# A change to a kernel

A Trainium2 kernel in Tile for eight cores. Each change is traced through the code before it is run; then its result is given, and at the end why.

## The inputs

From the reference program:

~~~python
kernel_name = 'mk_macaron_d1_jaxref_r4_713f3a'
~~~

The reference program's inputs, by name, type and shape, before any split over the cores:

~~~text
L0_attn_x: bfloat16 [8, 512, 256]
L0_attn_Wqkv: bfloat16 [4, 768, 256]
L0_attn_bqkv: bfloat16 [4, 768]
L0_attn_Wo: bfloat16 [4, 256, 256]
L0_attn_bo: bfloat16 [4, 256]
L0_ffn_Wc: bfloat16 [256, 32, 4]
L0_ffn_bc: bfloat16 [32, 4]
L0_ffn_W1: bfloat16 [32, 4, 256, 32]
L0_ffn_b1: bfloat16 [32, 4, 32]
L0_ffn_W2: bfloat16 [32, 4, 256, 32]
L0_ffn_b2: bfloat16 [32, 4, 256]
~~~

## The kernel

This version passes the check below.

~~~python
from contextlib import ExitStack
from concourse import mybir
from concourse.masks import make_identity
from concourse.libnrt import PhysicalAddress, logical_to_physical_core_id
from concourse.replica_groups import get_dma_mask_from_physical
CH = ("core_a", "core_b", "hbm")
BF = mybir.dt.bfloat16
F32 = mybir.dt.float32
ALU = mybir.AluOpType
ACTF = mybir.ActivationFunctionType
AX = mybir.AxisListType
ENG = mybir.EngineType
def input_shard_spec():
    return {
        "L0_attn_x": (CH, None, None),
        "L0_ffn_W1": (CH, None, None, None),
        "L0_ffn_W2": (CH, None, None, None),
        "L0_attn_Wqkv": (("core_a", "core_b"), "hbm", None),
        "L0_attn_Wo": (("core_a", "core_b"), "hbm", None),
    }
def kernel(tc, ins, outs):
    nc = tc.nc
    x = ins["L0_attn_x"]
    out = outs[0]
    with (
        tc.sbuf_pool(name="per", bufs=1) as per,
        tc.sbuf_pool(name="wk", bufs=2) as wk,
        tc.psum_pool(name="ps", bufs=1) as ps,
    ):
        turn = {"A": 0, "B": 0}
        ring = {"A": ("S", "T"), "B": ("Q", "C", "K", "C")}
        nbuf = {"S": 2, "T": 2, "C": 2, "Q": 1, "K": 1}
        def bank(tag, dt=F32, shape=None):
            shape = shape or ([128, 512] if dt == F32 else [128, 1024])
            if tag in turn:
                r = ring[tag]
                t = r[turn[tag] % len(r)]
                turn[tag] += 1
                tag = t
            return ps.tile(shape, dt, name="bk" + tag, tag=tag, bufs=nbuf[tag])
        pid = nc.sync.partition_id()
        w1s = per.tile([128, 16, 64], BF, name="w1s")
        xb = per.tile([128, 4, 256], BF, name="xb")
        wc = per.tile([128, 2, 128], BF, name="wc")
        w2s = per.tile([128, 4, 8, 32], BF, name="w2s")
        tieL = per.tile([128, 128], BF, name="tieL")
        was = per.tile([128, 4, 256], BF, name="was")
        b1 = per.tile([128, 128], BF, name="b1")
        b2 = per.tile([128, 256], BF, name="b2")
        bqkv = per.tile([128, 768], BF, name="bqkv")
        bo = per.tile([128, 256], BF, name="bo")
        nc.vector.memset(tieL[:], 0.0)
        nc.vector.memset(tieL[0:3, :], 1.0)
        nc.vector.memset(bqkv[:], 0.0)
        with tc.manual_schedule(engines={ENG.SP, ENG.Activation}):
            nc.sync.dma_start(out=w1s[:], in_=ins["L0_ffn_W1"][:, :, :, :].rearrange("e s (p h) f -> p (e s) (h f)", h=2))
            nc.scalar.dma_start(out=xb[:], in_=x[0].rearrange("(k p) d -> p k d", p=128))
            nc.sync.dma_start(out=wc[:], in_=ins["L0_ffn_Wc"][:, :, :].rearrange("(h p) e s -> p h (e s)", p=128))
            nc.scalar.dma_start(out=w2s[:].rearrange("p e q f -> p e (q f)"), in_=ins["L0_ffn_W2"][:, :, :, :].rearrange("e s (p q) f -> (s p) e (q f)", q=8))
            nc.sync.dma_start(out=tieL[0:1, :], in_=ins["L0_ffn_bc"][:, :].rearrange("e s -> (e s)").unsqueeze(0))
            nc.sync.dma_start(out=bqkv[0:4, :], in_=ins["L0_attn_bqkv"][:, :])
            nc.sync.dma_start(out=b1[:], in_=ins["L0_ffn_b1"][:, :, :].rearrange("e s f -> e (s f)").unsqueeze(0).to_broadcast([4, 32, 128]))
            nc.sync.dma_start(out=b2[:], in_=ins["L0_ffn_b2"][:, :, :].rearrange("e s d -> (e s) d"))
        order = tc.manual_schedule(engines={ENG.PE, ENG.DVE, ENG.Activation, ENG.Pool})
        order.__enter__()
        W1 = per.tile([128, 8, 1024], BF, name="W1")
        W2 = [per.tile([128, 8, 512], BF, name=f"W2{h}") for h in range(2)]
        WQ = per.tile([128, 8, 768], BF, name="WQ")
        WO = per.tile([128, 8, 256], BF, name="WO")
        ident = per.tile([128, 128], BF, name="ident")
        warm = per.tile([1, 1], F32, name="warm")
        nc.vector.memset(warm[:], 0.0)
        nc.scalar.activation(warm[:], warm[:], ACTF.Exp)
        mhalf = per.tile([128, 2], F32, name="mhalf")
        nc.vector.memset(mhalf[:], -0.5)
        tieF = per.tile([3, 32], F32, name="tieF")
        tieV = per.tile([3, 32], F32, name="tieV")
        tieH = per.tile([3, 32], BF, name="tieH")
        tieR = per.tile([128, 32], BF, name="tieR")
        masks = per.tile([128, 2], F32, name="masks")
        auxm = per.tile([128, 2], F32, name="auxm")
        ablk = [per.tile([128, 32, 4, 8], BF, name=f"ablk{a}") for a in range(2)]
        dmask = per.tile([128, 32], BF, name="dmask")
        sel = per.tile([128, 32, 4], BF, name="sel")
        bvD = per.tile([128, 2, 4, 128], BF, name="bvD")
        b2p = per.tile([128, 256], BF, name="b2p")
        bop = per.tile([128, 256], BF, name="bop")
        mpads = [per.tile([128, 2, 272], BF, name=f"mpad{j}") for j in range(4)]
        vps = [per.tile([128, 16, 17], BF, name=f"vp{j}") for j in range(4)]
        x1 = per.tile([128, 4, 256], F32, name="x1")
        x2 = per.tile([128, 4, 256], F32, name="x2")
        x1h = per.tile([128, 4, 256], BF, name="x1h")
        x1l = per.tile([128, 4, 256], BF, name="x1l")
        bof = per.tile([128, 256], F32, name="bof")
        ident2 = per.tile([128, 128], BF, name="ident2")
        xaT = per.tile([128, 2, 4, 128], BF, name="xaT")
        oTs = [per.tile([128, 2, 128], BF, name=f"oT{i}") for i in range(3)]
        oTp = per.tile([128, 2, 128, 4], BF, name="oTp")
        yTs = per.tile([128, 2, 128, 4], BF, name="yTs")
        ym = [per.tile([128, 256], BF, name=f"ym{j}") for j in range(4)]
        ys = [per.tile([128, 8, 256], BF, name=f"ys{j}") for j in range(4)]
        lns = {}
        def ln_t(v, k):
            st = wk.tile([128, 6], F32, name="st", tag="st", bufs=4)
            nc.vector.bn_stats(st[:], v)
            lns["t", k] = st
        def ln_pair(k, eps=1e-5):
            mv = wk.tile([128, 2, 2], F32, name="mvp", tag="mvp", bufs=2)
            for j in range(2):
                nc.vector.bn_aggr(mv[:, j], lns["t", k + j][:])
            ve = wk.tile([128, 2], F32, name="vep", tag="vep", bufs=2)
            nc.vector.tensor_scalar(ve[:], mv[:, :, 1], eps, None, ALU.add)
            rs = wk.tile([128, 2], F32, name="rsp", tag="rsp", bufs=2)
            nc.gpsimd.tensor_tensor(rs[:], ve[:], mhalf[:], ALU.pow)
            for j in range(2):
                lns["m", k + j], lns["r", k + j] = mv[:, j], rs[:, j:j + 1]
        def ln_a(v, o, k):
            nm = wk.tile([128, 1], F32, name="nm", tag="nm", bufs=4)
            nc.vector.scalar_tensor_tensor(nm[:], lns["m", k][:, 0:1], -1.0, lns["r", k], ALU.mult, ALU.mult)
            nc.scalar.activation(o, v, ACTF.Identity, bias=nm[:], scale=lns["r", k])
        def ln_p(v, o, k):
            nc.vector.tensor_scalar(o, v, lns["m", k][:, 0:1], lns["r", k], ALU.subtract, ALU.mult)
        def transposed(xn, k):
            pt = bank("S", BF, [128, 2, 128])
            for h in range(2):
                nc.tensor.transpose(pt[:, h, :], xn[:, k, h * 128:(h + 1) * 128], ident[:])
            return pt
        xn1 = wk.tile([128, 4, 256], BF, name="xn", tag="xn")
        make_identity(nc, ident[:])
        nc.gpsimd.iota(tieF[:], pattern=[[1, 32]], base=0, channel_multiplier=0, allow_small_or_imprecise_dtypes=True)
        nc.vector.memset(dmask[:], 0.0)
        for s in range(4):
            nc.vector.memset(dmask[32 * s:32 * s + 32, 8 * s:8 * s + 8], 1.0)
        nc.vector.tensor_scalar(ident2[:], ident[:], 2.0, None, ALU.mult)
        nc.vector.tensor_scalar(tieV[:], tieF[:], 1e-6 / 31.0, None, ALU.mult)
        nc.vector.tensor_copy(tieH[:], tieV[:])
        nc.vector.memset(tieR[:], 0.0)
        nc.vector.tensor_sub(tieR[0:3, :], tieV[:], tieH[:])
        nc.vector.tensor_copy(tieR[0:2, :], tieH[0:2, :])
        nc.vector.memset(tieR[0:1, :], 1.0)
        idv = ident[:].rearrange("p (r q c) -> p q r c", r=4, q=2)
        for q in range(2):
            nc.vector.tensor_reduce(masks[:, q:q + 1], idv[:, q], AX.XY, ALU.add)
            nc.vector.tensor_reduce(auxm[:, q:q + 1], idv[:, 1 - q, :, 0:1], AX.XY, ALU.add)
        nc.vector.tensor_copy(sel[:], ident[:, 0:4].unsqueeze(1).to_broadcast([128, 32, 4]))
        for a in range(2):
            nc.gpsimd.memset(ablk[a][:, 16:32], 0.0)
        w1m = per.tile([128, 4, 2, 4, 32], BF, name="w1m")
        nc.vector.tensor_copy(w1m[:].rearrange("p e h s f -> p e s h f"),
                              w1s[:].rearrange("p (e s) (h f) -> p e s h f", s=4, h=2))
        W1v = W1[:].rearrange("p r (e h q) -> p (r e) h q", e=4, h=2)
        WQv = WQ[:].rearrange("p r (c h q) -> p r c h q", c=3, h=2)
        WOv = WO[:].rearrange("p r (h q) -> p r h q", h=2)
        stack = ExitStack()
        cc = stack.enter_context(tc.collective(replica_groups=[list(range(8))],
                                               shared_outs=[W1[:], W2[0][:], W2[1][:], WQ[:], WO[:]], sems=5))
        def send(j, dst, src):
            inc = cc.remote_dma_broadcast_einops(dst[:], src, remote_sem=cc.sems[j], repeat="R p f -> S p R f")
            return lambda: cc.wait_inc(cc.sems[j], inc, acquire=[dst[:]])
        arrive = send(0, W1, w1m[:].rearrange("p a b c d -> p (a b c d)"))
        arrive()
        w2m = [per.tile([128, 4, 128], BF, name=f"w2m{h}") for h in range(2)]
        def flip_w2(h):
            nc.vector.transpose(out=w2m[h][:], in_=w2s[:, :, 4 * h:4 * h + 4, :].rearrange("p e q f -> p e (q f)"))
        ln_t(xb[:, 0, :], 0)
        ln_t(xb[:, 1, :], 1)
        ln_pair(0)
        ln_t(xb[:, 2, :], 2)
        ln_t(xb[:, 3, :], 3)
        ln_p(xb[:, 0, :], xn1[:, 0, :], 0)
        ln_pair(2)
        ln_p(xb[:, 1, :], xn1[:, 1, :], 1)
        flip_w2(0)
        ln_p(xb[:, 2, :], xn1[:, 2, :], 2)
        ln_p(xb[:, 3, :], xn1[:, 3, :], 3)
        flip_w2(1)
        def send_w2():
            waits = [send(1 + h, W2[h], w2m[h][:].rearrange("p a b -> p (a b)")) for h in range(2)]
            for w in waits:
                w()
            late = [(was[:, 0:3, :], ins["L0_attn_Wqkv"][0].rearrange("(c p) d -> p c d", p=128), was[0:1, 0, 0:1]),
                    (was[:, 3, :], ins["L0_attn_Wo"][0], was[0:1, 3, 0:1]),
                    (bo[:], ins["L0_attn_bo"][:, :].unsqueeze(0).to_broadcast([32, 4, 256]), bo[0:1, 0:1])]
            for d, i, t in late:
                nc.gpsimd.memset(t, 0.0)
            for d, i, t in late:
                nc.sync.dma_start(out=d, in_=i)
            nc.gpsimd.memset(bvD[:], 0.0)
            nc.gpsimd.tensor_copy(b2p[:].rearrange("p (c b) -> p b c", c=8), b2[:].rearrange("p (b c) -> p b c", c=8))
            for j in range(4):
                nc.gpsimd.memset(mpads[j][:], 0.0)
                nc.gpsimd.memset(vps[j][:], 1.0)
            nc.gpsimd.memset(oTp[:], 0.0)
            nc.gpsimd.memset(yTs[:], 0.0)
        def bias_constants():
            pb = bank("A", BF, [128, 2, 4])
            for j in range(2):
                nc.tensor.transpose(pb[:, j, :], bqkv[0:4, (4 + j) * 128:(5 + j) * 128], ident[0:4, 0:4])
            for i in range(4):
                nc.vector.tensor_copy(bvD[:, :, i, i::32], pb[:, 0:2, i:i + 1].to_broadcast([128, 2, 4]))
        def send_wa():
            nc.gpsimd.tensor_scalar(bo[:], bo[:], 0.25, 0.0, ALU.mult, ALU.add)
            pt = bank("A", BF)
            for c in range(4):
                for h in range(2):
                    nc.tensor.transpose(pt[:, (c * 2 + h) * 128:(c * 2 + h + 1) * 128],
                                        was[:, c, h * 128:(h + 1) * 128], ident[:])
            waits = []
            quarter = lambda o, i: nc.scalar.activation(o, i, ACTF.Identity, scale=0.25)
            for j, dst, a, b, copy in ((3, WQ, 0, 768, nc.vector.tensor_copy), (4, WO, 768, 1024, quarter)):
                wam = per.tile([128, b - a], BF, name=f"wam{j}")
                copy(wam[:], pt[:, a:b])
                waits.append(send(j, dst, wam[:]))
            for w in waits:
                w()
            stack.close()
        def fill(tag, n, cold=False):
            b = bank(tag)
            for _ in range(n):
                nc.tensor.matmul(b[:], ident[:], (bqkv[:, 0:512] if cold else W1[:, 0, 0:512]), start=True, stop=True)
        def ffn(src, dst, xn, pre=None, post=None):
            permT = wk.tile([128, 512], BF, name="permT", tag="permT")
            perm = wk.tile([128, 4, 128], BF, name="perm", tag="perm")
            G = [wk.tile([128, 2, 128, 8], BF, name="G", tag="G", bufs=2) for _ in range(2)]
            wb, gb, xnT, ib = {}, {}, {}, {}
            def turn(k):
                wb[k] = bank("C" if pre and k > 1 else "AB"[k // 2])
                pt = wb[k][:, 0:128].bitcast(BF)
                for h in range(2):
                    nc.tensor.transpose(pt[:, h * 128:(h + 1) * 128], xn[:, k, h * 128:(h + 1) * 128], ident[:])
                nc.tensor.matmul(wb[k][:, 128:256].rearrange("p (n t) -> p n t", t=32), tieL[:],
                                 tieR[:].unsqueeze(1).to_broadcast([128, 4, 32]), start=True, stop=False)
                xnT[k] = wk.tile([128, 2, 128], BF, name="xnT", tag="xnT", bufs=4)
                nc.scalar.copy(xnT[k][:].rearrange("p h t -> p (h t)"), pt)
            def logits(k):
                lg = wb[k][:, 128:256].rearrange("p (n t) -> p n t", t=32)
                for h in range(2):
                    nc.tensor.matmul(lg, wc[:, h, :], xnT[k][:, h, :], start=False, stop=(h == 1))
            def pick(*ks):
                mx = {k: wk.tile([128, 4], F32, name="mx", tag="mx", bufs=4) for k in ks}
                lg = {k: wb[k][:, 128:256].rearrange("p (n t) -> p n t", t=32) for k in ks}
                for k in ks:
                    nc.vector.tensor_reduce(mx[k][:], lg[k], AX.X, ALU.max)
                for k in ks:
                    nc.vector.tensor_tensor(permT[:, 128 * k:128 * k + 128].rearrange("p (n t) -> p n t", t=32), lg[k],
                                            mx[k][:].unsqueeze(2).to_broadcast([128, 4, 32]), ALU.is_equal)
            def choose(k):
                pp = wb[k][:, 256:320].bitcast(BF)
                nc.tensor.transpose(pp, permT[:, k * 128:(k + 1) * 128], ident[:])
                nc.scalar.copy(perm[:, k, :], pp)
            def gather(a):
                gb[a] = [bank("AB"[a], shape=[128, 2, 2, 128]) for _ in range(4)]
                for i in range(2):
                    k = 2 * a + i
                    for h in range(2):
                        for j in range(4):
                            nc.tensor.matmul(gb[a][j][:, i, h, :], xn[32 * j:32 * j + 32, k, h::2],
                                             perm[32 * j:32 * j + 32, k, :], start=True, stop=True)
            def spread(a, js=range(4)):
                for j in js:
                    o = G[a][:, :, :, j::4].rearrange("p h e k -> p k h e")
                    if j % 2:
                        nc.scalar.copy(o, gb[a][j][:])
                    else:
                        nc.vector.tensor_copy(o, gb[a][j][:])
            def bias(a):
                ib[a] = [bank("AB"[a]) for _ in range(2)]
                for eb in range(2):
                    p = 64 * a + 32 * eb
                    r = slice(p, p + 32)
                    nc.tensor.matmul(ib[a][eb][:], b1[r], ident[r, p + 16 * eb:p + 16 * eb + 16].unsqueeze(2).to_broadcast([32, 16, 32]),
                                     start=True, stop=False)
            def inner(a, eb):
                for e16 in range(16):
                    e = eb * 16 + e16
                    for h in range(2):
                        nc.tensor.matmul(ib[a][eb][:, e16 * 32:(e16 + 1) * 32], W1v[:, e, h, :],
                                         G[a][:, h, 4 * e:4 * e + 4, :].rearrange("p s n -> p (s n)"),
                                         start=False, stop=(h == 1 and e16 == 15))
                if eb:
                    iv = ib[a][eb][:].rearrange("p (e s n) -> p e s n", e=16, s=4)
                    for s in range(4):
                        nc.scalar.activation(ablk[a][32 * s:32 * s + 32, 16:32, s, :],
                                             iv[32 * s:32 * s + 32, :, s, :], ACTF.Relu)
                else:
                    nc.vector.scalar_tensor_tensor(ablk[a][:, 0:16].rearrange("p e s n -> p e (s n)"),
                                                   ib[a][eb][:].rearrange("p (e q) -> p e q", e=16), 0.0,
                                                   dmask[:].unsqueeze(1).to_broadcast([128, 16, 32]), ALU.max, ALU.mult)
            rpT, rp, sb = {}, {}, {}
            def outer(a, eb, hs=(0, 1), split=False, flip=False):
                jobs = []
                for h in hs:
                    if eb == 0:
                        rpT[a, h] = wk.tile([128, 8, 128], BF, name=f"rpT{h}", tag=f"rpT{h}", bufs=2)
                    rb = bank("AB"[a])
                    for e16 in range(16):
                        e = eb * 16 + e16
                        nc.tensor.matmul(rb[:, e16 * 32:(e16 + 1) * 32], W2[h][:, e // 4, (e % 4) * 128:(e % 4) * 128 + 128],
                                         ablk[a][:, e].rearrange("p s n -> p (s n)"), start=True, stop=True)
                    o = rpT[a, h][:, :, eb * 64:eb * 64 + 64].rearrange("p n e -> p e n")
                    i = rb[:].rearrange("p (e n) -> p e n", n=8)
                    scalar = (eb == 1) != flip if len(hs) == 1 else h
                    jobs.append((nc.scalar.copy if scalar else nc.vector.tensor_copy, o, i))
                for n in ((slice(0, 4), slice(4, 8)) if split else (slice(0, 8),)):
                    for f, o, i in jobs:
                        f(o[:, :, n], i[:, :, n])
            def back(k, hs=(0, 1)):
                a = k // 2
                if k not in rp:
                    rp[k] = wk.tile([128, 4, 256], BF, name="rp", tag="rp", bufs=4)
                for h in hs:
                    tb = bank("AB"[a], BF, [128, 512])
                    for j in range(4):
                        nc.tensor.transpose(tb[:, j * 128:(j + 1) * 128], rpT[a, h][:, 4 * (k % 2) + j, :], ident[:])
                    scalar = k % 2 if len(hs) == 1 else h
                    cp = nc.scalar.copy if scalar else nc.vector.tensor_copy
                    cp(rp[k][:, :, 128 * h:128 * h + 128], tb[:].rearrange("p (j c) -> p j c", j=4))
            def scatter(k):
                sb[k] = bank("AB"[k // 2] if pre else "TQCC"[k], shape=[128, 256])
                if not pre:
                    nc.tensor.matmul(sb[k][:].rearrange("p (c b) -> p c b", c=8), ident2[:], src[:, k, :].rearrange("p (b c) -> p c b", c=8),
                                     start=True, stop=False)
                nc.tensor.matmul(sb[k][:], permT[:, 128 * k:128 * k + 128], b2p[:], start=bool(pre), stop=False)
                for j in range(4):
                    n = 4 * k + j
                    nc.tensor.matmul(sb[k][32 * j:32 * j + 32, :], permT[:, 32 * n:32 * n + 32], rp[k][:, j, :],
                                     start=False, stop=True)
            def add(k):
                nc.vector.scalar_tensor_tensor(dst(k).rearrange("p (b c) -> p b c", c=8), sb[k][:].rearrange("p (c b) -> p b c", c=8), 0.5,
                                               src[:, k, :].rearrange("p (b c) -> p b c", c=8), ALU.mult, ALU.add)
            if pre:
                us, keep, refill = pre
                for k in range(2):
                    ln_t(us[k], k)
                keep(0)
                ln_pair(0)
                for k in range(2, 4):
                    ln_t(us[k], k)
                keep(1)
                ln_pair(2)
                ln_a(src[:, 1, :], xn[:, 1, :], 1)
                ln_p(src[:, 0, :], xn[:, 0, :], 0)
                turn(0)
                turn(1)
                for k in range(2, 4):
                    ln_p(src[:, k, :], xn[:, k, :], k)
                logits(0)
                logits(1)
                pick(0, 1)
                turn(2)
                turn(3)
                refill(1)
                choose(0)
                logits(2)
                choose(1)
                logits(3)
                pick(2, 3)
                gather(0)
                choose(2)
                choose(3)
                spread(0)
                gather(1)
                bias(0)
                spread(1)
                inner(0, 0)
                inner(0, 1)
                bias(1)
                outer(0, 0)
                outer(0, 1)
                inner(1, 0)
                inner(1, 1)
                back(0)
                back(1)
                outer(1, 0)
                scatter(0)
                add(0)
                outer(1, 1, split=True)
                scatter(1)
                add(1)
                for k in (2, 3):
                    back(k)
                for k in (2, 3):
                    scatter(k)
                    add(k)
                return
            turn(0)
            turn(1)
            fill("K", 2, True)
            logits(0)
            logits(1)
            pick(0, 1)
            turn(2)
            turn(3)
            fill("K", 2, True)
            choose(0)
            choose(1)
            logits(2)
            logits(3)
            pick(2, 3)
            send_w2()
            gather(0)
            choose(2)
            choose(3)
            spread(0)
            gather(1)
            bias(0)
            spread(1)
            inner(0, 0)
            bias(1)
            inner(0, 1)
            inner(1, 0)
            inner(1, 1)
            bias_constants()
            for a in range(2):
                for eb in range(2):
                    outer(a, eb, (0,))
            for eb in range(2):
                outer(0, eb, (1,), flip=True)
            for k in range(2):
                back(k, (0,))
            send_wa()
            for eb in range(2):
                outer(1, eb, (1,), flip=True)
            for k in range(2):
                back(k, (1,))
            for k in range(2, 4):
                back(k, (0,))
            scatter(0)
            for k in range(2, 4):
                back(k, (1,))
            scatter(1)
            post(0, sb)
            for k in range(2, 4):
                scatter(k)
            post(2, sb)
        xna = wk.tile([128, 4, 256], BF, name="xn", tag="xn")
        def natural(v):
            return v.rearrange("p (b c) -> p b c", c=8)
        def keep1(k, sb):
            nc.scalar.activation(natural(x1[:, k, :]), sb[k][:].rearrange("p (c b) -> p b c", c=8), ACTF.Identity, scale=0.5)
        late = []
        def before_attention(k0, sb):
            for k in (k0, k0 + 1):
                ln_t(sb[k][:], k)
            ln_pair(k0, 4e-5)
            if k0 == 0:
                keep1(0, sb)
                keep1(1, sb)
                return
            fill("K", 4)
            for k in range(4):
                ln_p(sb[k][:].rearrange("p (c b) -> p b c", c=8), natural(xna[:, k, :]), k)
                pt = transposed(xna, k)
                nc.scalar.copy(xaT[:, :, :, 32 * k:32 * k + 32].rearrange("p h i m -> p h m i"),
                               pt[:].rearrange("p h (m i) -> p h m i", i=4))
                if k < 3:
                    fill("K", 1)
            late.extend(lambda k=k: keep1(k, sb) for k in (2, 3))
        ffn(xb, None, xn1, post=before_attention)
        def split(k):
            v = slice(k, k + 2)
            nc.gpsimd.tensor_copy(x1h[:, v], x1[:, v])
            nc.gpsimd.tensor_tensor(x1l[:, v], x1[:, v], x1h[:, v], ALU.subtract)
        split(0)
        qkb, vbs, q0s, kxs, q2s, pTs, obs, s1, s2, mts, os_ = ({} for _ in range(11))
        def kq(i):
            if i:
                b = bank("Q", shape=[128, 4, 128])
                qk = [b[:, g, :] for g in range(4)]
            else:
                b = [bank("T", shape=[128, 2, 128]) for _ in range(2)]
                qk = [b[g // 2][:, g % 2, :] for g in range(4)]
            for g in (2, 3, 0, 1):
                if g < 2:
                    nc.tensor.matmul(qk[g], bqkv[:, g * 128:(g + 1) * 128], ident[:, i:i + 1].to_broadcast([128, 128]),
                                     start=True, stop=False)
                for h in range(2):
                    nc.tensor.matmul(qk[g], WQv[:, 2 * i + g // 3, g % 3, h, :], xaT[:, h, i, :],
                                     start=(g >= 2 and h == 0), stop=(h == 1))
            qkb[i] = b
        def kq_out(i):
            qk = qkb[i]
            q0 = wk.tile([128, 2, 2, 128], BF, name="q0", tag="q0", bufs=4)
            kx = wk.tile([128, 2, 2, 128], BF, name="kx", tag="kx", bufs=4)
            q0s[i], kxs[i] = q0, kx
            if i == 0:
                for u in range(2):
                    nc.scalar.activation(kx[:, u], qk[1][:], ACTF.Identity, bias=auxm[:, u:u + 1], scale=masks[:, u:u + 1])
                    nc.vector.tensor_scalar(q0[:, u], qk[0][:], masks[:, u:u + 1], None, ALU.mult)
                return
            c = wk.tile([128, 4, 128], BF, name="qkc", tag="qkc")
            nc.scalar.copy(c[:], qk[:])
            for u in range(2):
                if i == 1:
                    nc.vector.tensor_scalar(q0[:, u], c[:, 0:2], masks[:, u:u + 1], None, ALU.mult)
                else:
                    nc.gpsimd.tensor_scalar(q0[:, u], c[:, 0:2], masks[:, u:u + 1], 0.0, ALU.mult, ALU.add)
                nc.gpsimd.tensor_scalar(kx[:, u], c[:, 2:4], masks[:, u:u + 1], auxm[:, u:u + 1], ALU.mult, ALU.add)
        def val(i, fills=0):
            b = bank("K")
            vbs[i] = b[:, 0:256]
            for _ in range(fills):
                nc.tensor.matmul(b[:], ident[:], W1[:, 0, 0:512], start=True, stop=True)
            for h in range(2):
                nc.tensor.matmul(vbs[i].rearrange("p (c e) -> p c e", c=2), xaT[:, h, i, :], WQv[:, 2 * i + 1, 1:3, h, :],
                                 start=(h == 0), stop=(h == 1))
        def bias_row(cs):
            if 0 in cs:
                vbs["b"] = bank("K", shape=[128, 256])
            b = vbs["b"]
            for c in cs:
                for h in range(2):
                    nc.tensor.matmul(b[:].rearrange("p (c e) -> p c e", c=2), bvD[:, h, c, :], WOv[:, 2 * c:2 * c + 2, h, :],
                                     start=(c == 0 and h == 0), stop=(c == 3 and h == 1))
            if 3 in cs:
                nc.scalar.copy(bof[:], b[:])
        def val_out(i):
            nc.scalar.copy(vps[i][:, :, 0:16], vbs[i].rearrange("p (h e) -> p h e", e=16))
        def scores(f, w, g, v, tag="T", mid=None):
            one, two = [], []
            if 0 <= f < 4:
                s1[f, w] = [bank("S") for _ in range(2)]
                one = [(s1[f, w][r], 2 * w + r, q0s[f], kxs[f]) for r in range(2)]
            if 0 <= g < 4:
                s2[g, v] = [bank(tag) for _ in range(2)]
                two = [(s2[g, v][r], 2 * v + r, kxs[g], q2s[g]) for r in range(2)]
            for n, jobs in enumerate(list(zip(one, two)) if one and two else [one + two]):
                if n and mid:
                    mid()
                for b in range(2):
                    for u in range(2):
                        sl = (b * 2 + u) * 128
                        for sb, r, lhs, rhs in jobs:
                            p = slice(32 * r, 32 * r + 32)
                            nc.tensor.matmul(sb[:, sl:sl + 128], lhs[p, u, b, :], rhs[p, u, b, :], start=True, stop=True)
        def first_out(i, w, r2):
            r = 2 * w + r2
            nc.vector.tensor_reduce(mpads[i][:, :, 32 * r + 16:32 * r + 16 + 129:128].rearrange("p u b -> p b u"),
                                    s1[i, w][r2][:].rearrange("p (b u k) -> p b u k", b=2, u=2), AX.X, ALU.max, negate=True)
        def shift(i):
            mts[i] = bank("C", BF, [128, 512])
            for u in range(2):
                for b in range(2):
                    nc.tensor.transpose(mts[i][:, (u * 2 + b) * 128:(u * 2 + b + 1) * 128],
                                        mpads[i][:, u, 16 * u + b * 128:16 * u + b * 128 + 128], ident[:])
        def shift_out(i):
            q2 = wk.tile([128, 2, 2, 128], BF, name="q2", tag="q2")
            nc.vector.tensor_tensor(q2[:].rearrange("p u b t -> p (u b t)"), mts[i][:], q0s[i][:].rearrange("p u b t -> p (u b t)"), ALU.add)
            q2s[i] = q2
        def second_out(i, w):
            for r2 in range(2):
                pT = wk.tile([128, 512], BF, name="pT", tag="pT", bufs=8)
                nc.scalar.activation(pT[:], s2[i, w][r2][:], ACTF.Exp, scale=0.25)
                pTs[i, 2 * w + r2] = pT
        def weigh(i, w, tag="C"):
            if i not in obs:
                obs[i] = bank(tag, shape=[128, 16, 17])
            for r in (2 * w, 2 * w + 1):
                for b in range(2):
                    for u in range(2):
                        sl = (b * 2 + u) * 128
                        hd = 8 * b + 2 * r + u
                        nc.tensor.matmul(obs[i][:, hd, :], pTs[i, r][:, sl:sl + 128], vps[i][:, hd, :], start=True, stop=True)
        def weigh_out(i):
            ob = obs[i]
            rc = wk.tile([128, 16], F32, name="rc", tag="rc")
            nc.vector.reciprocal(rc[:], ob[:, :, 16])
            o = wk.tile([128, 16, 16], BF, name="o", tag="o")
            nc.vector.tensor_tensor(o[:], ob[:, :, 0:16], rc[:].unsqueeze(2).to_broadcast([128, 16, 16]), ALU.mult)
            os_[i] = o
        def turn_o(i):
            ot = bank("C", BF, [128, 2, 128])
            for h in range(2):
                nc.tensor.transpose(ot[:, h, :], os_[i][:, 8 * h:8 * h + 8, :].rearrange("p a b -> p (a b)"), ident[:])
            (nc.vector.tensor_copy if i < 3 else nc.scalar.copy)(oTp[:, :, :, 3] if i == 3 else oTs[i][:], ot[:])
        ubs = []
        ubanks = []
        def project_start(t):
            b = bank(t, shape=[128, 2, 256])
            ubs.extend(b[:, j, :] for j in range(2))
            ubanks.append(b)
        def warm_up(n):
            for _ in range(n):
                nc.tensor.matmul(ubanks[-1][:].rearrange("p a b -> p (a b)"), ident[:], W1[:, 0, 0:512], start=True, stop=True)
        def project_more(u, parts):
            b = ubanks[u]
            for p in parts:
                if p == 0:
                    nc.tensor.matmul(b[:], sel[:].rearrange("p a b -> p (a b)"), bop[:].unsqueeze(1).to_broadcast([128, 2, 256]),
                                     start=True, stop=False)
                else:
                    nc.tensor.matmul(b[:], ident[:], (x1h, x1l)[p - 1][:, 2 * u:2 * u + 2], start=False, stop=False)
        def project(i, tag, copy, fills=0):
            b = bank(tag)
            for _ in range(fills):
                nc.tensor.matmul(b[:], ident[:], W1[:, 0, 0:512], start=True, stop=True)
            z = b[:, 0:256].rearrange("p (c m) -> p c m", c=2)
            for c in range(2):
                for h in range(2):
                    nc.tensor.matmul(z[:, c, :], WOv[:, 2 * i + c, h, :], oTs[i][:, h, :], start=(h == 0), stop=(h == 1))
            copy(yTs[:, :, :, i], z)
        def unpermute(ks):
            for k in ks:
                for c in range(2):
                    nc.tensor.matmul(ubs[k][:, 128 * c:128 * c + 128],
                                     yTs[:, c, 32 * k:32 * k + 32, :].rearrange("p a b -> p (a b)"), ident[:], start=False, stop=False)
        def project_last(ks):
            for k in ks:
                for h in range(2):
                    nc.tensor.matmul(ubs[k].rearrange("p (c e) -> p c e", c=2),
                                     oTp[:, h, 32 * k:32 * k + 32, :].rearrange("p a b -> p (a b)"),
                                     WOv[:, 6:8, h, :], start=False, stop=(h == 1 and k % 2 == 1))
        def at(f, i, *a):
            if 0 <= i < 4:
                f(i, *a)
        kq(0)
        kq_out(0)
        for f in late:
            f()
        kq(1)
        scores(0, 0, 9, 1)
        first_out(0, 0, 0)
        first_out(0, 0, 1)
        kq_out(1)
        val(0)
        val_out(0)
        bias_row((0, 1))
        scores(0, 1, 9, 0)
        kq(2)
        bias_row((2, 3))
        first_out(0, 1, 0)
        first_out(0, 1, 1)
        kq_out(2)
        for f in range(1, 4):
            scores(f, 0, f - 2, 1)
            first_out(f, 0, 0)
            shift(f - 1)
            shift_out(f - 1)
            first_out(f, 0, 1)
            at(second_out, f - 2, 1)
            if f == 1:
                kq(3)
                split(2)
            if f == 2:
                val(2)
                val_out(2)
                project_start("Q")
                warm_up(1)
            if f == 3:
                for w in range(2):
                    weigh(0, w, "K")
            scores(f, 1, f - 1, 0, mid=(lambda: warm_up(1)) if f > 1 else None)
            if f == 2:
                val(3)
            first_out(f, 1, 0)
            first_out(f, 1, 1)
            second_out(f - 1, 0)
            if f == 1:
                kq_out(3)
                nc.gpsimd.tensor_tensor(bop[:], bof[:], bo[:], ALU.add)
                val(1, 2)
                val_out(1)
            if f == 2:
                val_out(3)
        project_more(0, range(3))
        scores(9, 0, 2, 1)
        second_out(2, 1)
        shift(3)
        weigh_out(0)
        shift_out(3)
        weigh(1, 0)
        weigh(1, 1)
        scores(9, 0, 3, 0, "S")
        second_out(3, 0)
        weigh_out(1)
        scores(9, 0, 3, 1)
        second_out(3, 1)
        weigh(2, 0)
        weigh(2, 1)
        turn_o(0)
        weigh_out(2)
        project_start("K")
        project_more(1, range(3))
        weigh(3, 0, "S")
        turn_o(1)
        turn_o(2)
        weigh(3, 1)
        weigh_out(3)
        project(0, "S", nc.vector.tensor_copy)
        project(1, "T", nc.scalar.copy)
        project(2, "T", nc.scalar.copy)
        turn_o(3)
        unpermute((0, 1))
        project_last((0, 1))
        unpermute((2, 3))
        project_last((2, 3))
        idle = bank("S")
        def refill(n):
            for _ in range(n):
                nc.tensor.matmul(idle[:], ident[:], W1[:, 0, 0:512], start=True, stop=True)
        refill(8)
        def keep(j):
            nc.scalar.activation(x2[:, 2 * j:2 * j + 2], ubanks[j][:], ACTF.Identity)
        ov = out[:, :, :].rearrange("r (k p) d -> p r k d", p=128)
        with tc.collective(replica_groups=[list(range(8))], shared_outs=[t[:] for t in ys], sems=4) as cc:
            xn2 = wk.tile([128, 4, 256], BF, name="xn", tag="xn")
            ffn(x2, lambda k: ym[k][:], xn2, pre=(ubs, keep, refill))
            order.__exit__(None, None, None)
            cc.wait_entry_barrier(synchronizes=[t[:] for t in ys])
            for j in range(4):
                for arm in tc.SwitchCoreId([ENG.Pool], n=128):
                    rank = arm.logical % 8
                    phys = [logical_to_physical_core_id(arm.logical - rank + r, arm.node_id_4) for r in range(8)]
                    mask = [get_dma_mask_from_physical(p, phys[0]) for p in phys]
                    if rank:
                        pa = PhysicalAddress.from_phys(phys[0])
                        cc.remote_dma(ys[j][:, rank, :], ym[j][:], remote_sem=cc.sems[j], pid=pa.pnc, routing_id=pa.rid,
                                      dma_engine_mask=mask[rank])
                    else:
                        cc.wait_inc(cc.sems[j], sum(m.bit_count() for m in mask[1:]), acquire=[ys[j][:]])
            with tc.If(pid == 0):
                for j in range(4):
                    nc.sync.dma_start(out=ov[:, 0, j, :], in_=ym[j][:])
                    nc.sync.dma_start(out=ov[:, 1:8, j, :], in_=ys[j][:, 1:8, :])
~~~

## The check

Each version is built for the chip and then run in the instruction-level simulator with its race detector on. The run must end, and the outputs must be finite and agree with the reference within bounds. A version can fail by a data race, a semaphore race, a deadlock, NaN or inf, wrong values, a read of memory that it has not written, or a refusal by the build. The simulator fills memory that was never written with NaN and refuses most reads of bytes that still belong to an earlier tile. Tile gives a tile its slot at its first write; tiles of one tag take their slots in the order in which the code first writes them, while other ready work may be reordered; a deadlock over slots is found when the kernel is built.

## Change 1, to the kernel above

~~~diff
--- before.py
+++ after.py
@@ -448,13 +448,17 @@
                 keep1(1, sb)
                 return
             fill("K", 4)
-            for k in range(4):
-                ln_p(sb[k][:].rearrange("p (c b) -> p b c", c=8), natural(xna[:, k, :]), k)
-                pt = transposed(xna, k)
-                nc.scalar.copy(xaT[:, :, :, 32 * k:32 * k + 32].rearrange("p h i m -> p h m i"),
-                               pt[:].rearrange("p h (m i) -> p h m i", i=4))
-                if k < 3:
-                    fill("K", 1)
+            for k in (1, 0, 3, 2):
+                (ln_a if k % 2 else ln_p)(sb[k][:].rearrange("p (c b) -> p b c", c=8), natural(xna[:, k, :]), k)
+                if k % 2:
+                    continue
+                for m in (k, k + 1):
+                    pt = transposed(xna, m)
+                    (nc.scalar.copy if m % 2 else nc.vector.tensor_copy)(
+                        xaT[:, :, :, 32 * m:32 * m + 32].rearrange("p h i m -> p h m i"),
+                        pt[:].rearrange("p h (m i) -> p h m i", i=4))
+                    if m < 3:
+                        fill("K", 1)
             late.extend(lambda k=k: keep1(k, sb) for k in (2, 3))
         ffn(xb, None, xn1, post=before_attention)
         def split(k):
@@ -524,7 +528,7 @@
             if 0 <= g < 4:
                 s2[g, v] = [bank(tag) for _ in range(2)]
                 two = [(s2[g, v][r], 2 * v + r, kxs[g], q2s[g]) for r in range(2)]
-            for n, jobs in enumerate(list(zip(one, two)) if one and two else [one + two]):
+            for n, jobs in enumerate(list(zip(one, two)) if one and two else [[j] for j in one] if mid else [one + two]):
                 if n and mid:
                     mid()
                 for b in range(2):
@@ -624,10 +628,7 @@
         kq_out(1)
         val(0)
         val_out(0)
-        bias_row((0, 1))
-        scores(0, 1, 9, 0)
-        kq(2)
-        bias_row((2, 3))
+        scores(0, 1, 9, 0, mid=lambda: kq(2))
         first_out(0, 1, 0)
         first_out(0, 1, 1)
         kq_out(2)
@@ -642,26 +643,27 @@
                 kq(3)
                 split(2)
             if f == 2:
-                val(2)
-                val_out(2)
+                bias_row((2, 3))
+                val(1)
+                val_out(1)
                 project_start("Q")
-                warm_up(1)
             if f == 3:
+                val(3)
+                val_out(3)
                 for w in range(2):
                     weigh(0, w, "K")
             scores(f, 1, f - 1, 0, mid=(lambda: warm_up(1)) if f > 1 else None)
             if f == 2:
-                val(3)
+                val(2)
             first_out(f, 1, 0)
             first_out(f, 1, 1)
             second_out(f - 1, 0)
             if f == 1:
                 kq_out(3)
                 nc.gpsimd.tensor_tensor(bop[:], bof[:], bo[:], ALU.add)
-                val(1, 2)
-                val_out(1)
+                bias_row((0, 1))
             if f == 2:
-                val_out(3)
+                val_out(2)
         project_more(0, range(3))
         scores(9, 0, 2, 1)
         second_out(2, 1)
~~~

### Trace

1. The diff, hunk by hunk.
 a. `before_attention`: chunk order becomes 1, 0, 3, 2. Odd chunks use `ln_a` (Activation) and even ones `ln_p` (DVE). Transposes for m = k, k+1 follow each even chunk, and the `xaT` copies alternate DVE/Activation. Tags touched: S, K and `nm`.
 b. `scores`: with only `one` jobs and a `mid`, the two jobs are split so that `mid` runs between them.
 c. Before the f loop: `bias_row((0, 1))` and `bias_row((2, 3))` go away, and `kq(2)` moves inside `scores(0, 1, 9, 0)`. Tags: K, S, Q.
 d. The f loop: at f == 1 `val(1, 2)` and `val_out(1)` leave and `bias_row((0, 1))` arrives after the `bop` add. At f == 2 `bias_row((2, 3))`, `val(1)`, `val_out(1)` come in, one `warm_up(1)` is dropped, and `val(2)`, `val_out(2)` take the later place. At f == 3 `val(3)`, `val_out(3)` appear. Tags: K and Q; tiles: `bof`, `bop`, `vps`.

2. Hunk a, operands. `ln_a(v, o, k)` computes `nm` on DVE from `lns["m", k]` and `lns["r", k]`, then runs `nc.scalar.activation(o, v, ACTF.Identity, bias=nm[:], scale=lns["r", k])`. Here `v` is `sb[k]` viewed [128, 32, 8] and `o` is `natural(xna[:, k, :])`, also [128, 32, 8]. ScalarE may read PSUM, and the output is in SBUF. The value is (x − mean)·rs, the same as `ln_p` gives. Both `ln_pair(0)` and `ln_pair(2)` have run by then, and `mvp`/`rsp` have two slots each, so all four statistics are live. `nm` has four slots for two uses.

3. Hunk a, order. At k=1, `ln_a` then `continue`. At k=0, `ln_p`, then m=0 and m=1 are transposed: both `xna` chunks are written above. k=3 then k=2 follow, then m=2 and m=3. Each m writes columns 32m to 32m+31 of `xaT`, so all 128 are covered once. Does S run short? It has two slots, and each `pt` is freed by the copy issued right after its transposes, so four uses rotate. The fills come at m = 0, 1, 2, the same three as before. Nothing is missing in this hunk.

4. Hunk b and the head of hunk c. `scores(0, 1, 9, 0, mid=lambda: kq(2))`: `one` has two entries and `two` is empty, so the list is `[[j0], [j1]]`. PE runs j0's four matmuls, then `kq(2)`, then j1's four. Does `kq(2)` find its Q slot? Q has one slot, held by `kq(1)`'s bank, whose reader `nc.scalar.copy(c[:], qk[:])` is in `kq_out(1)`, called earlier. The S slots were freed by `first_out(0, 0, 0)` and `first_out(0, 0, 1)`. `kq_out(2)` still follows `kq(2)`. The other call with a `mid` at f = 1 passes None, and for f = 2, 3 both `one` and `two` are non-empty, so those calls keep the zip path. This closes without a cycle.

5. Hunk d, tag K by hand. Writes in order: `val(0)` (read by `val_out(0)`), `bias_row((0, 1))` at the end of f=1, `bias_row((2, 3))` in f=2 into the same tile `vbs["b"]`, `nc.scalar.copy(bof[:], b[:])`, `val(1)`/`val_out(1)`, `val(2)`/`val_out(2)`, `val(3)`/`val_out(3)`, `weigh(0, w, "K")`. Between the two `bias_row` calls f=2 uses S, T and C, not K, so the single slot is not requested while the accumulation is open. Its start falls at c=0,h=0 and its stop at c=3,h=1. Every K tile has its reader before the next K write, so no slot deadlock follows.

6. Hunk d, `vps`. `weigh(0, ...)` at f=3 reads `vps[0]`, filled before the loop. `weigh(1, ...)` comes after the loop, with `val_out(1)` in f=2. `vps[2]` and `vps[3]` are filled in f=2 and f=3. All are in time.

7. Hunk d, Q. `project_start("Q")` only creates the tile. Its first write is now `warm_up(1)` from the `mid` at f=2, after `kq_out(3)` released `kq(3)`'s bank in f=1. The later `project_more(0, range(3))` opens with `start=True`, so the lost `warm_up` changes no result.

8. Hunk d, `bof`. Who writes `bof`? The tile is made by `bof = per.tile([128, 256], F32, name="bof")`. No memset or DMA names it. The only writer printed is in `bias_row`: `if 3 in cs: nc.scalar.copy(bof[:], b[:])`, so only the call with (2, 3) writes it. Its only reader is `nc.gpsimd.tensor_tensor(bop[:], bof[:], bo[:], ALU.add)`.
 Before the change, `bias_row((2, 3))` stood ahead of the f loop, so the write came before the f=1 read. After it, the trip f=1 runs `kq_out(3)`, then the add that reads `bof`, then `bias_row((0, 1))`, whose `3 in cs` test is false. The write comes in trip f=2. Hence the add reads `bof` with nothing written to it.

9. Could scheduling put the copy ahead of the add? Dependencies come from the order in which code accesses the tile: read first, write later gives a write-after-read edge, which holds the Activation copy behind the Pool add. Pool and Activation are also in `manual_schedule`, so issue order is the code's. Nothing moves the write forward. `bof` is in a pool with bufs=1 and its own tag, so there is no older `bof` whose contents it could inherit; with the slot given at first write, the read even precedes the slot.

10. Consequence further on: `bop` enters `project_more` through `bop[:].unsqueeze(1).to_broadcast([128, 2, 256])` as a matmul operand for both u=0 and u=1. Never-written SBUF is NaN in the simulator, so if the read itself were let through, NaN would reach `ubs`, `x2` and the outputs. The read is met before that spread.

11. Weighing. Hunks a, b and c close, and the K and Q rotations hold. The certain fault, on every schedule, is the `bop` add at f=1 reading `bof` one trip before its only writer. The first failure is expected as a read of memory never written. NaN downstream is the second possibility, and a refusal by the builder of a read from a tile without a slot is the third.

Verdict before the run: it reads memory that it has not written, or goes out of bounds (chance of passing: 2 in 100).

### Result

The version read memory that it had not written, or went out of bounds.

~~~text
concourse.bass_interp.WorkerFailure: Worker process crashed during simulation: 1 (exit code 1), 2 (exit code 1), 5 (exit code 1), 6 (exit code 1), 7 (exit code 1)
Worker 1 raised RuntimeError: Attempt to read data for sbuf tensor bof_167 (id: 49) accessed memory that's uninitialized
(The other workers' errors are in this exception's `raised`, and on stderr.)
~~~

## Trying a fix

Step 8 of the trace found this fault. The message's `bof_167` is the tile `bof`: at f == 1 the `bop` add reads it, one trip before `bias_row((2, 3))` writes it. The add must follow that call and precede `project_more(0, range(3))`; f == 2 supplies that place.

~~~diff
--- before.py
+++ after.py
@@ -645,4 +645,5 @@
             if f == 2:
                 bias_row((2, 3))
+                nc.gpsimd.tensor_tensor(bop[:], bof[:], bo[:], ALU.add)
                 val(1)
                 val_out(1)
@@ -661,5 +662,4 @@
             if f == 1:
                 kq_out(3)
-                nc.gpsimd.tensor_tensor(bop[:], bof[:], bo[:], ALU.add)
                 bias_row((0, 1))
             if f == 2:
~~~

The add now follows the only writer of `bof`, and both readers of `bop` stay after the loop. Pool waits there for the Activation copy, which waits for the bias matmuls; none of these waits for later Pool work, so no cycle appears. No tile or slot is added. The remaining risk is a second fault that the crash hid, in the reordered normalisation or the K rotation, and none shows in the code. Chance of passing: 90 in 100.

The patched version passed the check.

The run confirms that, with the add placed behind `bias_row((2, 3))`, the check finds nothing else; the patched version was not run on a chip. The patch cures the fault, because the add now depends on the copy that fills `bof`. It gives up no part of the change. The regrouped `before_attention`, the split in `scores` and the K rotation passed only together, so none is proven alone.

## Why change 1 failed

The deciding rule is the check's own: a read of memory that was never written fails when a `tensor_tensor` such as this add makes it, and a write placed later in the code does not serve an earlier read. In the original kernel the add stood in the same trip, protected by `bias_row((2, 3))` ahead of the loop.

A chip would be harmed too (not run): `bop` would be built from whatever bytes lay in that tile, and `project_more` feeds it into both output banks.

The trace in hindsight. The forecast before the run named the right failure. Step 8 decided it, by listing the writers of the tile and placing the add against them. Step 9 closed the escape: tile dependencies follow code order, so a later write cannot move ahead of the read.

The result settles the ranking in step 11: the build went through and the read failed in simulation, so neither a refusal by the builder nor NaN in the outputs came first.

The patched version leaves the rest of the change as it was, so its pass agrees with what steps 2 to 7 conclude.

To carry over. When a multi-part producer is moved into later loop trips, find the one call whose condition actually writes the result tile, and check that every read meant to get that result, including one on another engine, stands after that call in the code.
